# A change to a kernel

A Trainium2 kernel in raw Bass for eight cores. Each change is traced through the code before it is run; then its result is given, and at the end why.

## The inputs

From the reference program:

~~~python
kernel_name = 'mk_recurrent_d1_jaxref_1024_638c44'
def setup_inputs(seed: int = 0):
    np.random.seed(seed)
    _w = jnp.asarray
    def _L0_attn_setup():
        import jax, jax.numpy as jnp
        import numpy as np
        D_MODEL = 1024
        N_HEADS = 16
        def get_freqs(seq, n_dim):
            inv = 1.0 / 10000.0 ** (jnp.arange(0, n_dim, 2, dtype=jnp.float32) / n_dim)
            pos = jnp.arange(seq, dtype=jnp.float32)
            return pos[:, None] * inv[None, :]
        def rope(x, freq):
            xf = x.astype(jnp.float32)
            x1 = xf[..., 0::2]
            x2 = xf[..., 1::2]
            cos = jnp.cos(freq)[None, :, None, :]
            sin = jnp.sin(freq)[None, :, None, :]
            r1 = x1 * cos - x2 * sin
            r2 = x1 * sin + x2 * cos
            out = jnp.stack([r1, r2], axis=-1).reshape(x.shape)
            return out.astype(x.dtype)
        key = jax.random.key(seed)
        k1, k2, k3, k4, k5 = jax.random.split(key, 5)
        batch, seq = (2, 2048)
        x = jax.random.normal(k1, (batch, seq, D_MODEL), dtype=jnp.float16)
        scale = jnp.float16(0.02)
        qw = jax.random.normal(k2, (D_MODEL, D_MODEL), dtype=jnp.float16) * scale
        kw = jax.random.normal(k3, (D_MODEL, D_MODEL), dtype=jnp.float16) * scale
        vw = jax.random.normal(k4, (D_MODEL, D_MODEL), dtype=jnp.float16) * scale
        ow = jax.random.normal(k5, (D_MODEL, D_MODEL), dtype=jnp.float16) * scale
        return {'x': x, 'qw': qw, 'kw': kw, 'vw': vw, 'ow': ow}
    _L0_attn_in = _L0_attn_setup()
    def _L0_ffn_setup():
        import jax, jax.numpy as jnp
        import numpy as np
        K = 2
        key = jax.random.key(seed)
        k1, k2, k3, k4 = jax.random.split(key, 4)
        B, S, D, E, O = (4, 2048, 1024, 8, 1024)
        x = jax.random.normal(k1, (B, S, D), dtype=jnp.float32)
        Wg = jax.random.normal(k2, (E, D), dtype=jnp.float32) * 0.02
        We = jax.random.normal(k3, (E, O, D), dtype=jnp.float32) * (1.0 / np.sqrt(D))
        be = jax.random.normal(k4, (E, O), dtype=jnp.float32) * 0.01
        return {'x': x, 'Wg': Wg, 'We': We, 'be': be}
    _L0_ffn_in = _L0_ffn_setup()
    _d = {
        "L0_attn_x": _L0_attn_in["x"],
        "L0_attn_qw": _L0_attn_in["qw"],
        "L0_attn_kw": _L0_attn_in["kw"],
        "L0_attn_vw": _L0_attn_in["vw"],
        "L0_attn_ow": _L0_attn_in["ow"],
        "L0_ffn_Wg": _L0_ffn_in["Wg"],
        "L0_ffn_We": _L0_ffn_in["We"],
        "L0_ffn_be": _L0_ffn_in["be"],
    }
    _x0 = _d["L0_attn_x"]
    _d["L0_attn_x"] = jax.random.normal(jax.random.fold_in(jax.random.key(seed), 1), (16, 2048, 1024), dtype=_x0.dtype)
    del _x0
    return _d
~~~

## The kernel

This version passes the check below. Parts that the changes do not touch are left out, as marked.

~~~python
import contextlib
import numpy as np
import concourse.bass as bass
import concourse.mybir as mybir
from concourse.bass_utils import run_bass_kernel_spmd
F32 = mybir.dt.float32
F16 = mybir.dt.float16
I32 = mybir.dt.int32
ALU = mybir.AluOpType
AF = mybir.ActivationFunctionType
AX = mybir.AxisListType
NCORE = 8
D = 1024
S = 2048
NSEQ = 2
T = NSEQ * S
NT = T // 128
NTS = S // 128
NH = 16
HD = 64
NCH = 8
NE = 8
NQG = 4
NG = T // 512
NSLOT = T * 2 // 128 + NE - 1
NROW = NSLOT * 128
EPS16 = float(np.float16(1e-5))
NHP = NH // 2
VP = 192
XG = 4
NGRP = (NSLOT + XG - 1) // XG
SC = 1.0 / 32.0
YR = 8
GA = 5
POOL_ADDS = 28
FRONT_TO = 100
OUT_FROM = 270
RAW = 7
LAST_TILES = 4
MOE_LEAD = 2 * XG
LEAD_PAIRS = 14
LEAD_PART = 0.6
W_LATE = [2 * c + 1 for c in range(NCH)]
LATE_AT = {(i, 0, NCH - 1): x for i, x in enumerate((3, 5, 11, 13, 15))}
MOE_SPLIT = (NSLOT // XG - 1) * XG
QK = [(g, pr) for g in range(GA) for pr in range(8)]
for _lo in (0, 4):
    QK += [(g, pr) for g in range(GA, NG) for pr in range(_lo, _lo + 4)]
USE = [8 * i for i in range(GA)] + [8 * GA + 4 * i for i in range(6)]
USE_OF = [max(u for u in range(len(USE)) if USE[u] <= gp) for gp in range(64)]
USE_LAST = [(USE + [64])[u + 1] - 1 for u in range(len(USE))]
SCATTER = (list(range(8)) + list(range(14, 20)) + list(range(8, 14))
           + list(range(20, NT)))
GATE_ORDER = (0, 1, 2, 4, 5, 6, 3, 7)
TURNS = {}
GATES = {}
def _turn(slot, pos, t, gated=True):
    TURNS.setdefault((slot, pos), []).append((t, gated))
    if gated:
        nxt = (slot, pos + 1) if pos < 15 else (slot + 1, 0)
        GATES.setdefault(nxt, []).append(t)
for _i in range(4):
    _turn(0, 10 + _i, 4 + _i)
# ... lines 64 to 73 left out
SUMS = {(0, 10): 0, (0, 15): 1, (1, 5): 2, (1, 10): 3, (1, 15): 4, (2, 7): 5,
        (2, 11): 6}
SCALE = {(0, 8): (4, 5), (0, 9): (6, 7), (0, 14): (8, 9), (0, 15): (10, 11),
# ... lines 77 to 79 left out
PIECES = {}
# ... lines 81 to 84 left out
STAT_ORDER = (2, 4, 5, 6, 3, 7)
ROOT = {(0, 12): 2, (1, 1): 4, (1, 6): 5, (1, 11): 6, (2, 0): 3, (2, 5): 7}
RC = {t: t + 1 for t in range(4)}
# ... lines 88 to 90 left out
TURN_SEQ = [(t, True) for t in range(4)]
# ... lines 92 to 94 left out
SCALE_SEQ = [0, 1, 2, 3]
# ... lines 96 to 98 left out
SCALED = {t: i + 1 for i, t in enumerate(SCALE_SEQ)}
GATE_SEQ = [t for g in GATE_ORDER for t in range(4 * g, 4 * g + 4)]
def first_col(qg, kc):
    return max(0, kc - 4 * qg) * 128
VISITS = ([(hu, (0, 1, 2, 3)) for hu in range(NHP)]
          + [(hu, (0, 1, 2)) for hu in range(NHP, 2 * NHP)]
          + [(hu, (3,)) for hu in range(NHP, 2 * NHP)])
STEPS = []
UNITS = []
VLAST = []
for _v, (_hu, _qgs) in enumerate(VISITS):
    for _qg in _qgs:
        _u = len(UNITS)
        _n0 = len(STEPS)
        for _kc in range(4 * _qg + 4):
            STEPS.append((_u, _v, _hu, _qg, _kc))
        UNITS.append((_v, _hu, _qg, _n0, len(STEPS) - 1))
    VLAST.append(len(STEPS) - 1)
N = len(STEPS)
NI = N // 2
DIAG = {n: i for i, n in enumerate(
    n for n in range(N) if STEPS[n][4] >= 4 * STEPS[n][3])}
VFIRST = [0] + [n + 1 for n in VLAST[:-1]]
def make_plan():
    front = []
    for t in range(4 * (GA + 1), NT):
        front.append(("tr", (t,)))
    front += [("wm", (0,)), ("wm", (1,))]
    def v_atoms(g):
        return [("v", (t, half, c)) for t in range(4 * g, 4 * g + 4)
                for half in range(2) for c in range(NCH)]
    def qk_atoms(gps):
        return [("qk", (gp, ab, c)) for gp in gps for ab in range(2)
                for c in range(NCH)]
# ... lines 133 to 135 left out
    front += qk_atoms(range(8 * GA + 12, 64))
    front.append(("fdone", 0))
    def m_unit(j, half):
        return [("moe", (j, half, c)) for c in range(NCH)]
    def o_unit(j, half):
        return [("o", (j, half, c)) for c in range(NCH)]
# ... lines 142 to 144 left out
    moe += [m_unit(j, 0) for j in range(MOE_SPLIT, NSLOT)]
    moe.append([("half0", 0)])
    moe += [m_unit(j, 1) for j in range(MOE_SPLIT, NSLOT)]
    moe.append([("begin", 0)])
    outs = [o_unit(j, half) for j in range(NT) for half in range(2)]
    g_units = [("g", (j, half)) for j in range(NT) for half in range(2)]
# ... lines 151 to 156 left out
    def load(n):
        w = 512 - first_col(STEPS[n][3], STEPS[n][4])
        act = 2 * w * 0.00083 + 0.07
        pe = 3 * w * 0.00042 + 0.05
        return act, pe
    act, pe = [], []
    for i in range(NI):
        a0, p0 = load(2 * i)
        a1, p1 = load(2 * i + 1)
        tail = i >= 2 and STEPS[2 * i - 2][0] != STEPS[2 * i - 3][0]
        act.append(a0 + a1 + (1.7 if tail else 0.0))
        pe.append(p0 + p1)
    quota = [0.0] * NI
    def spread(lo_i, hi_i, n):
        lo, hi = 0.0, 20.0
        for _ in range(60):
            lam = (lo + hi) / 2
            got = sum(max(0.0, (lam * act[i] - pe[i]) / 0.216)
                      for i in range(lo_i, hi_i))
            lo, hi = (lam, hi) if got < n else (lo, lam)
        for i in range(lo_i, hi_i):
            quota[i] = max(0.0, (lo * act[i] - pe[i]) / 0.216)
# ... lines 179 to 201 left out
    def try_aload(i):
        nonlocal a_next
        while ("half0" in seen and a_next < NG
               and (a_next < 2 or o_done >= 4 * (a_next - 2) + 3)
               and tb_done >= lastu[a_next]):
            plan.append(("aload", a_next))
            a_at[a_next] = i
            a_next += 1
    def try_gather(i):
        nonlocal y_next
        while ("begin" in seen and y_next < NT
               and (y_next < YR or (o_done >= y_next - YR
                                    and f_next > min(y_next - YR, RAW - 1)))):
            plan.append(("gather", y_next))
            y_ok[y_next] = i + (8 + y_next if y_next < YR else 6)
            y_next += 1
    def put(i, atom):
        nonlocal o_done
        kind, j = atom
        plan.append((kind, j))
        if kind in ("half0", "begin"):
            seen[kind] = i
            try_aload(i)
            try_gather(i)
        if kind == "g" and j[1] == 1:
            gated.append([j[0], 0, i])
        if kind == "o" and j[1:] == (1, NCH - 1):
            o_done = j[0]
            try_aload(i)
            try_gather(i)
    def ready(unit, i):
        if unit[0][0] != "o":
            return True
        j = unit[0][1][0]
        if j // 4 not in a_at or a_at[j // 4] > i - 4:
            return False
        return j < RAW or (f_next >= RAW and zs_at.get(j, i) < i)
    def choose(i):
        nonlocal g_last
        a_g = (len(gated) < 4 and g_units
               and y_ok.get(g_units[0][1][0], i + 1) <= i)
        other = units and ready(units[0], i)
        if a_g and not (g_last and other):
            g_last = True
            return [g_units.pop(0)]
        g_last = False
        return units.pop(0) if other else None
    def act_ops(i, most):
        nonlocal f_next
        done = 0
        for x in list(gated):
            k, stage, at = x
            if stage == 3:
                if at < i:
                    plan.append(("zs", k))
                    zs_at[k] = i
                    gated.remove(x)
            elif at < i or stage > 0:
                while x[1] < 3 and done < most:
                    plan.append(("act", (k, x[1])))
                    x[1], x[2] = x[1] + 1, i
                    done += 1
        if f_next < RAW and zs_at.get(f_next, i) < i and o_done >= f_next:
            plan.append(("fin", f_next))
            f_next += 1
            try_gather(i)
    for i in range(NI + 1):
        if i < NI:
            plan.append(("S", i))
        if due_x is not None:
            plan.append(("tailx", due_x))
            due_x = None
        act_ops(i, 3 if len(gated) > 2 else 2)
        if i < NI:
            credit += quota[i]
        while credit >= 1.0 and (units or open_) and i < NI:
            if not open_:
                open_ = choose(i) or []
                if not open_:
                    break
            atom = open_.pop(0)
            put(i, atom)
            if atom[0] == "fdone":
# ... lines 285 to 288 left out
        if i < NI and 2 * i in DIAG:
            plan.append(("cau", i))
        if i >= 1:
            plan.append(("pv", i - 1))
            n1 = 2 * i - 1
            u, v = STEPS[n1][0], STEPS[n1][1]
            for (d, ub) in [x for x in due_b if x[0] <= i]:
                plan.append(("tailb", ub))
                tb_done = ub
            due_b = [x for x in due_b if x[0] > i]
            try_aload(i)
            if UNITS[u][4] == n1:
                plan.append(("taila", u))
                due_x = u
                due_b.append((i + 2, u))
                if VLAST[v] == n1 and v + 2 < len(VISITS):
                    plan.append(("load", v + 2))
    plan.append(("tailx", due_x))
    for (d, ub) in due_b:
        plan.append(("tailb", ub))
        tb_done = ub
    try_aload(NI)
    k = NI + 1
    while units or open_:
        open_ = open_ or choose(k) or []
        if not open_:
# ... lines 315 to 317 left out
            continue
        put(k, open_.pop(0))
    return plan
def unit_of(kind, j):
    if kind in ("v", "qk", "moe", "o"):
        return (kind, j[0], j[1])
    if kind in ("tr", "wm"):
        return (kind, j[0], 0)
    if kind == "g":
        return (kind, j[0], j[1])
    return None
PLAN = make_plan()
UID = {}
for _kind, _j in PLAN:
    _u = unit_of(_kind, _j)
    if _u is not None and _u not in UID:
        UID[_u] = len(UID)
MOE_N = {}
# ... lines 336 to 338 left out
def bank(*u):
    return UID[u] % 2, UID[u] // 2
def build_nc():
    nc = bass.Bass("TRN2", target_bir_lowering=False)
    x_h = nc.dram_tensor("x_c", [T, D], F16, kind="ExternalInput").ap()
    qw_h = nc.dram_tensor("qw", [D, D], F16, kind="ExternalInput").ap()
    kw_h = nc.dram_tensor("kw", [D, D], F16, kind="ExternalInput").ap()
    vw_h = nc.dram_tensor("vw", [D, D], F16, kind="ExternalInput").ap()
    ow_h = nc.dram_tensor("ow", [D, D], F16, kind="ExternalInput").ap()
    wg_h = nc.dram_tensor("wg", [NE, D], F32, kind="ExternalInput").ap()
    we_h = nc.dram_tensor("we", [16, 128, NE * 512], F32,
                          kind="ExternalInput").ap()
    be_h = nc.dram_tensor("be", [NE, D], F32, kind="ExternalInput").ap()
    rope_h = nc.dram_tensor("c_rope", [4, 128, 1536], F32,
                            kind="ExternalInput").ap()
    tri_h = nc.dram_tensor("c_tri", [128, 128], F16, kind="ExternalInput").ap()
    idn_h = nc.dram_tensor("c_idn", [128, 128], F16, kind="ExternalInput").ap()
    rc_h = nc.dram_tensor("c_rt", [128, 9 + NSLOT], F32,
                          kind="ExternalInput").ap()
    out_h = nc.dram_tensor("out_c", [T, D], F32, kind="ExternalOutput").ap()
    we16 = nc.dram_tensor("we16", [16, 128, NE * 512], F16,
                          kind="Internal").ap()
    q_sp = nc.dram_tensor("q_sp", [NSEQ, 4, 2, 128, S], F16,
                          kind="Internal").ap()
    k_sp = nc.dram_tensor("k_sp", [NSEQ, 4, 2, 128, S], F16,
                          kind="Internal").ap()
    v_sp = nc.dram_tensor("v_sp", [NSEQ, NHP, 128, NTS, VP], F16,
                          kind="Internal").ap()
    at_sp = nc.dram_tensor("at_sp", [NSEQ, D, S], F16, kind="Internal").ap()
    wmT_sp = nc.dram_tensor("wmT_sp", [NE, T], F16, kind="Internal").ap()
    xs_sp = nc.dram_tensor("xs_sp", [NROW, D], F16, kind="Internal").ap()
    sl_sp = nc.dram_tensor("sl_sp", [NROW, 8], F32, kind="Internal").ap()
    y_sp = nc.dram_tensor("y_sp", [NROW, D], F32, kind="Internal").ap()
    ctx = contextlib.ExitStack()
    with ctx:
        sbt = lambda name, shape, dt: ctx.enter_context(
            nc.sbuf_tensor(name, shape, dt))[:]
        AR = sbt("AR", [128, 102400], F16)
        ar0 = nc.sbuf_base - 204800
        def c16(off, cols):
            return AR[:, off // 2:off // 2 + cols]
        def c32(off, cols):
            return AR[:, off // 2:off // 2 + 2 * cols].bitcast(F32)
# ... lines 382 to 423 left out
        aT = [c16(32768 + 8192 * i, 4096) for i in range(2)]
        xt = [c16(106496 + 2048 * i, 1024) for i in range(4)]
        ot = [c32(114688 + 4096 * i, 1024) for i in range(3)]
        wmT2 = c16(139264, T)[0:8, :]
        raw = ([c32(16384 + 4096 * i, 1024) for i in range(4)]
# ... lines 429 to 466 left out
        PA = ctx.enter_context(nc.psum_tensor("PA", [128, 1024], F32))[:]
        PB = ctx.enter_context(nc.psum_tensor("PB", [128, 1024], F32))[:]
        PV2 = ctx.enter_context(nc.psum_tensor("PV2", [128, 1024], F32))[:]
        PC6 = ctx.enter_context(nc.psum_tensor("PC6", [128, 512], F32))[:]
        PC7 = ctx.enter_context(nc.psum_tensor("PC7", [128, 512], F32))[:]
# ... lines 472 to 474 left out
        one = lambda n: ctx.enter_context(nc.semaphore(n))
# ... lines 476 to 500 left out
        sxs, sys_, sy = ring("sxs", 2), ring("sys", 4), ring("sy", YR)
        s_fin = one("s_fin")
        saT, sxt, so = ring("saT", 2), ring("sxt", 4), ring("so", 3)
        s_sc, s_ex, s_cau, s_pv, s_pve = (one("s_sc"), one("s_ex"),
                                          one("s_cau"), one("s_pv"),
                                          one("s_pve"))
        s_ln, s_rb, s_att = one("s_ln"), one("s_rb"), one("s_att")
        s_cmb, s_sig, s_zs, s_ot = (one("s_cmb"), ring("s_sig", 3),
                                    one("s_zs"), one("s_ot"))
        s_mm, s_ev = ring("s_mm", 2), ring("s_ev", 2)
        d3 = lambda a: a.rearrange("q (t e) -> q t e", e=8)
# ... lines 512 to 517 left out
        def xnT_of(t):
            g = t // 4
            b = 2 if g == 6 else (0 if g == 7 else g % 2)
            return xnT[b].rearrange("p (c n) -> p c n", c=NCH)[
                :, :, (t % 4) * 128:(t % 4 + 1) * 128]
        def lhs_of(t, c):
            g = t // 4
            b = 2 if g == 6 else (0 if g == 7 else g % 2)
            return xnT[b][:, c * 512 + (t % 4) * 128:
                          c * 512 + (t % 4 + 1) * 128]
        def rhs_of(g, c):
            b = 2 if g == 6 else (0 if g == 7 else g % 2)
            return xnT[b][:, c * 512:(c + 1) * 512]
        def ev(e, *u):
            b, k = bank(*u)
            e.wait_ge(s_ev[b], k + 1)
        def sync_prog(e):
# ... lines 535 to 576 left out
            for kind, j in PLAN:
# ... lines 578 to 635 left out
                elif kind == "half0":
# ... lines 637 to 640 left out
                    for t in range(4):
                        e.dma_start(xt[t][:, :], x_h[rows(t), :]
                                    ).then_inc(sxt[t], 16)
                elif ((kind == "o" and j[1:] == (1, NCH - 1)
                       and j[0] >= RAW) or kind == "fin"):
                    t = j if kind == "fin" else j[0]
                    e.wait_ge(s_ot, t + 1)
                    e.dma_start(out_h[rows(t), :], ot[t % 3][:, :]
                                ).then_inc(so[t % 3], 16)
                    if t + 4 < NT:
                        e.dma_start(xt[t % 4][:, :], x_h[rows(t + 4), :]
                                    ).then_inc(sxt[t % 4], 16)
            for i in range(3):
                e.wait_ge(so[i], 16 * ((NT - i + 2) // 3))
        def load_x(e, g):
            e.dma_start(
                xn[:, 4 * g * D:4 * (g + 1) * D].rearrange(
                    "p (t d) -> p t d", t=4),
                x_h[512 * g:512 * (g + 1), :].rearrange(
                    "(t p) d -> p t d", p=128)).then_inc(sxg[g], 16)
        def load_tab(e, u):
            if u >= 2:
                e.wait_ge(s_add, USE_LAST[u - 2] + 1)
            e.dma_start(tab[u % 2][:, :], rope_h[QK[USE[u]][0] % 4, :, :]
                        ).then_inc(stab[u % 2], 16)
        def store_v(e, g):
            s, tg = g // 4, g % 4
            e.dma_start(
                v_sp[s, :, :, 4 * tg:4 * tg + 4, :].rearrange(
                    "h p t w -> p h (t w)"),
                vt.rearrange("q (h w) -> q h w", h=NHP)).then_inc(svs, 16)
        def store_qk(e, gp):
            g, pr = QK[gp]
            s, tg, jj = g // 4, g % 4, pr % 4
            sp = q_sp if pr < 4 else k_sp
            e.wait_ge(s_add, gp + 1)
            e.dma_start(
                sp[s, jj, :, :, tg * 512:(tg + 1) * 512
                   ].rearrange("r p n -> p r n"),
                stg[gp % 3].rearrange("p (r n) -> p r n", r=2)
            ).then_inc(sst[gp % 3], 16)
# ... lines 682 to 698 left out
        def load_xs(e, g):
            n = min(XG * 128, NROW - g * XG * 128)
            r0 = g * XG * 128
            e.dma_start(
                xsT[g % 2].rearrange("k (c n) -> k c n", c=NCH)[:, :, 0:n],
                xs_sp[r0:r0 + n, :], transpose=True).then_inc(sxs[g % 2], 16)
        def load_a(e, gi):
            b, s, tg = gi % 2, gi // 4, gi % 4
            last = max(u for u, un in enumerate(UNITS)
                       if un[1] // NHP == s and un[2] == tg)
            for p in range(2):
                e.wait_ge(sat[p], 16 * len(range(p, last + 1, 2)))
            if gi >= 2:
                ev(e, "o", 4 * (gi - 2) + 3, 0)
                ev(e, "o", 4 * (gi - 2) + 3, 1)
            e.dma_start(aT[b].rearrange("k (c q) -> k c q", c=NCH),
                        at_sp[s, :, tg * 512:(tg + 1) * 512].rearrange(
                            "(c k) q -> k c q", k=128)
                        ).then_inc(saT[b], 16)
        def gpsimd_prog(e):
# ... lines 719 to 722 left out
            def pool_add(gp):
                r2 = rot[gp % 2]
                if gp >= 3:
                    e.wait_ge(sst[gp % 3], 16 * (gp // 3))
                e.tensor_add(stg[gp % 3][:, :], r2[:, 0:1024],
                             r2[:, 1024:2048]).then_inc(s_add)
# ... lines 729 to 731 left out
                if gp == 2:
                    n = NSLOT - 64
                    e.dma_start(
                        xs_sp[64 * 128:NROW, :].rearrange(
                            "(i p) d -> p i d", p=128),
                        zer.unsqueeze(1).broadcast_to([128, n, D])
                    ).then_inc(szf, 16)
                    sl3 = sl_sp.rearrange("(p i) k -> p (i k)", p=128)
                    for h in range(2):
                        e.dma_start(sl3[:, 4 * NSLOT * h:4 * NSLOT * (h + 1)],
                                    zer.bitcast(F32)[:, 0:4 * NSLOT]
                                    ).then_inc(szd, 16)
                if gp >= 4 and gp % 3 == 1:
                    x = W_LATE[(gp - 4) // 3]
                    e.dma_start(we16[x, :, :], we_h[x, :, :],
                                max_dma_last_dim=4096).then_inc(scast, 16)
            bound = e.to_reg(NROW - 1)
            def zero_tails():
                e.wait_ge(s_zix, 1)
                for x in range(NE):
                    e.indirect_dma_start(
                        out=xs_sp[:, :],
                        out_offset=bass.IndirectOffsetOnAxis(
                            ap=zidx[:, x:x + 1], axis=0),
                        in_=zer[:, :], in_offset=None,
                        bounds_check=bound, oob_is_err=False
                    ).then_inc(szt, 16)
            e.wait_ge(s_pos, 1)
            e.wait_ge(szf, 16)
            for k, t in enumerate(SCATTER):
                for pi in (pos1i, pos2i):
                    e.indirect_dma_start(
                        out=xs_sp[:, :],
                        out_offset=bass.IndirectOffsetOnAxis(
                            ap=pi[:, t:t + 1], axis=0),
                        in_=xtile(t), in_offset=None,
                        bounds_check=bound, oob_is_err=False
                    ).then_inc(ssc[k // 4], 16)
                if k == 7:
                    zero_tails()
            def cast_in(x):
                e.dma_start(wcol[x][:, :], we_h[x, :, :],
                            max_dma_last_dim=4096).then_inc(swe2, 16)
            def gather(t):
                r = t % YR
                if t >= YR:
                    u = t - YR
                    if u < RAW:
                        e.wait_ge(s_fin, u + 1)
                    else:
                        ev(e, "o", u, 0)
                        ev(e, "o", u, 1)
                for pi, yb in ((pos1i, y1b), (pos2i, y2b)):
                    e.indirect_dma_start(
                        out=yb[r][:, :], out_offset=None, in_=y_sp[:, :],
                        in_offset=bass.IndirectOffsetOnAxis(
                            ap=pi[:, t:t + 1], axis=0),
                        bounds_check=bound, oob_is_err=False
                    ).then_inc(sy[r], 16)
            def send_weights(t):
                for q, wp in enumerate((w1p, w2p)):
                    e.indirect_dma_start(
                        out=sl_sp[:, :],
                        out_offset=bass.IndirectOffsetOnAxis(
                            ap=wp[:, t:t + 1], axis=0),
                        in_=meta[:, 2 * t + q:2 * t + q + 8],
                        in_offset=None,
                        bounds_check=bound, oob_is_err=False
                    ).then_inc(ssl[q], 16)
            def late_in(x):
                e.dma_start(wcol[x][:, :], we16[x, :, :]).then_inc(swe, 16)
            def residual(t):
                e.wait_ge(sxt[t % 4], 16 * (t // 4 + 1))
                e.tensor_add(ot[t % 3][:, :], ot[t % 3][:, :],
                             xt[t % 4][:, :]).then_inc(s_ot)
            for kind, j in PLAN:
                if kind == "qk" and j[1:] == (1, NCH - 1):
                    gp = j[0]
                    ev(e, "qk", gp, 0)
                    ev(e, "qk", gp, 1)
                    if 8 * GA < gp <= 8 * GA + 8:
                        for t in range(4 * (gp - 8 * GA - 1),
                                       4 * (gp - 8 * GA)):
                            send_weights(t)
                    if gp == 8 * GA:
                        e.wait_ge(ssc[5], 128)
                        e.wait_ge(s_tev, len(TURN_SEQ))
                        cast_in(0)
                        e.wait_ge(s_meta, 1)
                        e.wait_ge(szd, 32)
                    elif gp == 8 * GA + 2:
                        e.wait_ge(ssc[6], 128)
                        ev(e, "tr", 26, 0)
                        ev(e, "tr", 27, 0)
                        cast_in(2)
                    elif gp == 8 * GA + 4:
                        e.wait_ge(ssc[7], 128)
                        ev(e, "tr", 30, 0)
                        ev(e, "tr", 31, 0)
                        cast_in(4)
                    elif gp == 8 * GA + 8:
                        ev(e, "v", 31, 0)
                        ev(e, "v", 31, 1)
                        cast_in(6)
                        cast_in(8)
                    elif gp == 8 * GA + 11:
                        e.wait_ge(svs, 16 * NG)
                        cast_in(10)
                        cast_in(12)
                        cast_in(14)
                    elif gp == 8 * GA + 15:
                        e.wait_ge(scast, 128)
                        late_in(7)
                    elif gp == 8 * GA + 19:
                        late_in(9)
                elif kind == "fdone":
                    e.wait_ge(s_add, 64)
                    for i in range(3):
                        e.wait_ge(sst[i], 16 * len(range(i, 64, 3)))
                    late_in(1)
                elif kind == "moe" and j in LATE_AT:
                    ev(e, "moe", j[0], 0)
                    late_in(LATE_AT[j])
                elif kind == "half0":
                    ev(e, "moe", NSLOT - 1, 0)
                    e.dma_start(owS.rearrange("k (c n) -> k c n", c=NCH),
                                ow_h.rearrange("(c k) n -> k c n", k=128)
                                ).then_inc(sow, 16)
                elif kind == "begin":
                    ev(e, "moe", NSLOT - 1, 1)
                    for i in range(4):
                        e.wait_ge(sys_[i], 16 * len(range(i, 2 * NSLOT, 4)))
                elif kind == "aload":
                    load_a(e, j)
                elif kind == "gather":
                    gather(j)
                elif kind == "fin":
                    e.wait_ge(s_fin, j + 1)
                    residual(j)
                elif (kind == "o" and j[1:] == (1, NCH - 1)
                        and j[0] >= RAW):
                    ev(e, "o", j[0], 0)
                    ev(e, "o", j[0], 1)
                    residual(j[0])
        def vector_prog(e):
            e.memset(ones16[:, :], 1.0).then_inc(s_one)
            nb = [0]
            def bn(ins):
                ins.then_inc(s_bn)
                nb[0] += 1
            def tile_stats(t):
                for h in range(2):
                    o = 12 * (t % 4) + 6 * h
                    bn(e.bn_stats(bst[:, o:o + 6],
                                  xtile(t)[:, 512 * h:512 * h + 512]))
            def centre(lo, hi):
                e.wait_ge(s_bn, nb[0])
                for t in range(lo, hi):
                    o = 12 * (t % 4)
                    bn(e.bn_aggr(mv[:, 2 * t:2 * t + 2], bst[:, o:o + 12]))
                e.wait_ge(s_bn, nb[0])
                bn(e.tensor_copy(mvh[:, 2 * lo:2 * hi], mv[:, 2 * lo:2 * hi]))
                e.wait_ge(s_bn, nb[0])
                mk = mvh.rearrange("p (t k) -> p k t", k=2)[:, :, lo:hi]
                bn(e.tensor_scalar(mneg[:, lo:hi], mk[:, 0, :], -1.0, None,
                                   op0=ALU.mult))
                e.tensor_scalar(s16[:, lo:hi], mk[:, 1, :], EPS16, None,
                                op0=ALU.add).then_inc(s_s16)
                e.wait_ge(s_bn, nb[0])
                for t in range(lo, hi):
                    e.tensor_scalar(xtile(t), xtile(t), mneg[:, t:t + 1],
                                    None, op0=ALU.add).then_inc(s_xc)
            def invert(lo, hi):
                e.wait_ge(s_sqr, RC[lo])
                e.reciprocal(rcp[:, lo:hi], r16[:, lo:hi]).then_inc(s_rc)
            def pieces():
                for g in STAT_ORDER:
                    e.wait_ge(sxg[g], 16)
                    for t in range(4 * g, 4 * g + 4):
                        tile_stats(t)
                        yield
                    centre(4 * g, 4 * g + 4)
                    yield
                    invert(4 * g, 4 * g + 4)
            def gate_sum(q):
                g = GATE_ORDER[q]
                e.wait_ge(s_gate, 4 * (q + 1))
                e.tensor_reduce(
                    lgall[:, 32 * g:32 * g + 32].rearrange(
                        "p (t e) -> p t e", e=8),
                    PC7[:, 0:96].rearrange("p (t s e) -> p t e s", t=4, s=3),
                    axis=AX.X, op=ALU.add).then_inc(s_gev)
            def turned_by(gp, ab, PG):
                src = PG.unsqueeze(1).broadcast_to([128, 2, 512])
                tb = tab[USE_OF[gp] % 2].rearrange("p (k n) -> p k n", k=3)
                ro = rot[gp % 2][:, 1024 * ab:1024 * ab + 1024].rearrange(
                    "p (k n) -> p k n", k=2)
                return e.tensor_mul(ro, src, tb[:, 1 - ab:3 - ab, :])
            def new_use(gp):
                u = USE_OF[gp]
                if gp == USE[u]:
                    e.wait_ge(stab[u % 2], 16 * (u // 2 + 1))
                if gp >= 2:
                    e.wait_ge(s_add, gp - 1)
            def rope_add(gp):
                if gp >= 3:
                    e.wait_ge(sst[gp % 3], 16 * (gp // 3))
                if gp == POOL_ADDS:
                    e.wait_ge(s_add, POOL_ADDS)
                e.tensor_add(stg[gp % 3][:, :], rot[gp % 2][:, 0:1024],
                             rot[gp % 2][:, 1024:2048]).then_inc(s_add)
            def rope(gp):
                PG = PA if gp % 2 == 0 else PB
                new_use(gp)
                for ab in range(2):
                    e.wait_ge(s_qk, 2 * gp + ab + 1)
                    turned_by(gp, ab, PG[:, 512 * ab:512 * ab + 512]
                              ).then_inc(s_rope)
                if gp - 1 >= POOL_ADDS:
                    e.wait_ge(s_rope, 2 * gp)
                    rope_add(gp - 1)
# ... lines 953 to 976 left out
            def done(ins):
                ins.then_inc(s_rv)
                nv[0] += 1
# ... lines 980 to 997 left out
            def choose():
                e.wait_ge(s_gev, NG)
                e.wait_ge(srt, 16)
                top(lgall[:, :], oh1, v1a, edt)
                e.wait_ge(s_rv, nv[0])
                done(e.scalar_tensor_tensor(
                    l2a[:, :], oh1, -1e30, lgall[:, :], op0=ALU.mult,
                    op1=ALU.add))
                top(l2a[:, :], oh2, v2a, dent)
                e.wait_ge(s_rv, nv[0])
                e.tensor_sub(dst[:, :], v2a[:, :], v1a[:, :])
                e.tensor_add(msk16[:, :], oh1, oh2).then_inc(s_msk)
# ... lines 1010 to 1081 left out
                e.wait_ge(s_rv, nv[0])
                e.tensor_copy(eidx[0:1, 0:NSLOT], rts[0:1, 0:NSLOT]
                              ).then_inc(s_route)
            def weigh():
                e.wait_ge(s_edt, 1)
                e.tensor_scalar(dent[:, :], edt[:, :], 1.0, None, op0=ALU.add
                                ).then_inc(s_w)
                e.wait_ge(s_w, 1)
                e.reciprocal(w1t[:, :], dent[:, :]).then_inc(s_w)
                e.wait_ge(s_w, 2)
                e.tensor_mul(w2t[:, :], edt[:, :], w1t[:, :]).then_inc(s_w)
                e.tensor_copy(w116[:, :], w1t[:, :]).then_inc(s_w)
                e.wait_ge(s_w, 4)
                e.tensor_copy(w216[:, :], w2t[:, :]).then_inc(s_w)
                e.tensor_copy(w132[:, :], w116[:, :]).then_inc(s_w)
                e.wait_ge(s_w, 6)
                e.tensor_copy(w232[:, :], w216[:, :]).then_inc(s_w)
                e.tensor_tensor(d3(wm32[:, :]), d3(oh1), bc(w132[:, :]),
                                op=ALU.mult).then_inc(s_w)
                e.wait_ge(s_w, 8)
                e.tensor_tensor(d3(l2a[:, :]), d3(oh2), bc(w232[:, :]),
                                op=ALU.mult).then_inc(s_w)
                e.wait_ge(s_w, 9)
                e.tensor_add(wm16[:, :], wm32[:, :], l2a[:, :]
                             ).then_inc(s_wm)
                done(e.memset(meta[:, 2 * NT:2 * NT + 8], 0.0))
                mt = meta[:, 0:2 * NT].rearrange("p (t q) -> p t q", q=2)
                for q, (pi, wp, ww) in enumerate(((pos1i, w1p, w132),
                                                  (pos2i, w2p, w232))):
                    e.wait_ge(s_rv, nv[0])
                    done(e.tensor_copy(mt[:, :, q], ww[:, :]))
                    done(e.tensor_single_scalar(wp[:, :], pi[:, :], 7,
                                                op=ALU.logical_shift_right))
                    done(e.tensor_copy(w1t[:, :], pi[:, :]))
                    e.wait_ge(s_rv, nv[0])
                    done(e.tensor_copy(w2t[:, :], wp[:, :]))
                    done(e.tensor_scalar(w1t[:, :], w1t[:, :],
                                         float(NSLOT), None, op0=ALU.mult))
                    e.wait_ge(s_rv, nv[0])
                    done(e.scalar_tensor_tensor(
                        w1t[:, :], w2t[:, :], float(1 - 128 * NSLOT),
                        w1t[:, :], op0=ALU.mult, op1=ALU.add))
                    e.wait_ge(s_rv, nv[0])
                    if q == 0:
                        done(e.tensor_copy(wp[:, :], w1t[:, :]))
                    else:
                        e.tensor_copy(wp[:, :], w1t[:, :]).then_inc(s_meta)
            stat = pieces()
            for slot in range(GA):
                for p in range(16):
                    if p >= 8:
                        rope(8 * slot + p - 8)
                    if PIECES.get((slot, p)):
                        next(stat, None)
                    if (slot, p) in SUMS:
                        gate_sum(SUMS[(slot, p)])
                    if (slot, p) == (3, 1):
                        gate_sum(7)
                        choose()
                    elif (slot, p) == (3, 7):
                        place()
                    elif (slot, p) == (4, 1):
                        weigh()
            e.wait_ge(s_rope, 16 * GA)
            rope_add(8 * GA - 1)
            e.wait_ge(stri, 16)
            e.tensor_scalar(cap[:, :], tri[:, :], 65504.0, None,
                            op0=ALU.mult).then_inc(s_cap)
            for i in range(2, 4):
                e.wait_ge(ssc[i], 128)
            e.wait_ge(s_cap, 1)
            for kind, j in PLAN:
                if kind == "tr":
                    t = j[0]
                    b, k = bank("tr", t, 0)
                    e.wait_ge(s_mm[b], k + 1)
                    e.tensor_copy(xnT_of(t), (t6, t7)[b].rearrange(
                        "p (c n) -> p c n", c=NCH)).then_inc(s_ev[b])
                elif kind == "v" and j[2] == NCH - 1:
                    t, half = j[0], j[1]
                    b, k = bank("v", t, half)
                    if half == 0 and t % 4 == 0:
                        e.wait_ge(svs, 16 * (t // 4))
                    e.wait_ge(s_mm[b], k + 1)
                    e.tensor_copy(
                        vt5[:, 4 * half:4 * half + 4, t % 4, 0:3:2, :],
                        PCs[b].rearrange("q (h a d) -> q h a d", h=4, a=2)
                    ).then_inc(s_ev[b])
                elif kind == "qk" and j[2] == NCH - 1:
                    gp, ab = j[0], j[1]
                    b, k = bank("qk", gp, ab)
                    if ab == 0:
                        new_use(gp)
                    e.wait_ge(s_mm[b], k + 1)
                    turned_by(gp, ab, PCs[b]).then_inc(s_ev[b])
                    if ab == 1:
                        ev(e, "qk", gp, 0)
                        ev(e, "qk", gp, 1)
                        rope_add(gp)
                        if gp == 8 * GA + 13:
                            e.wait_ge(s_slot, 16)
                            e.tensor_copy(wsl[:, :], slt.rearrange(
                                "p (i k) -> p i k", k=8)[:, :, 0]
                                ).then_inc(s_wsl)
                elif kind == "wm":
                    hf = j[0]
                    b, k = bank("wm", hf, 0)
                    e.wait_ge(s_mm[b], k + 1)
                    e.tensor_copy(wmTs[:, 128 * hf:128 * hf + 128],
                                  (t6, t7)[b][:, 0:128]).then_inc(s_ev[b])
                elif kind == "taila":
                    ua, last = j % 2, UNITS[j][4]
                    e.wait_ge(s_pv, last + 1)
                    if j >= 2:
                        e.wait_ge(s_att, j - 1)
                    e.tensor_copy(at2[ua][0:64, :], PV2[0:64, 0:512])
                    e.tensor_copy(at2[ua][64:128, :], PV2[64:128, 512:1024]
                                  ).then_inc(s_pve)
                elif kind == "tailb":
                    ua = j % 2
                    e.wait_ge(s_pve, j + 1)
                    e.wait_ge(s_rb, j + 1)
                    if j >= 2:
                        e.wait_ge(sat[ua], 16 * (j // 2))
                    e.tensor_mul(att[ua][:, :], at2[ua][:, :], rb[:, :]
                                 ).then_inc(s_att)
                elif kind == "cau":
                    for n in (2 * j, 2 * j + 1):
                        w0 = first_col(STEPS[n][3], STEPS[n][4])
                        e.wait_ge(s_ex, n + 1)
                        eb = pair(expb[n % 4], w0, w0 + 128)
                        e.tensor_tensor(
                            eb, eb, cap.unsqueeze(1).broadcast_to(
                                [128, 2, 128]), op=ALU.min).then_inc(s_cau)
                elif kind == "moe" and j[2] == NCH - 1:
                    t, half = j[0], j[1]
                    b, k = bank("moe", t, half)
                    n = MOE_N[(t, half)]
                    if n == 0:
                        e.wait_ge(s_add, 64)
                        e.wait_ge(s_wsl, 1)
                    if n >= 4:
                        e.wait_ge(sys_[n % 4], 16 * (n // 4))
                    e.wait_ge(s_mm[b], k + 1)
                    e.tensor_scalar(ysb[n % 4][:, :], PCs[b][:, :],
                                    wsl[:, t:t + 1], None, op0=ALU.mult
                                    ).then_inc(s_ev[b])
                elif kind == "g":
                    t, half = j
                    b, k = bank("g", t, half)
                    r = t % YR
                    hs = slice(half * 512, half * 512 + 512)
                    if half == 0:
                        e.wait_ge(sy[r], 32 * (t // YR + 1))
                    e.wait_ge(s_mm[b], k + 1)
                    e.tensor_add(y1b[r][:, hs], PCs[b][:, :], y1b[r][:, hs]
                                 ).then_inc(s_ev[b])
                    if half == 1:
                        ev(e, "g", t, 0)
                        ev(e, "g", t, 1)
                        e.tensor_add(y1b[r][:, :], y1b[r][:, :],
                                     y2b[r][:, :]).then_inc(s_cmb)
                elif kind == "zs":
                    r = j % YR
                    e.wait_ge(s_sig[2], j + 1)
                    e.tensor_mul(y1b[r][:, :], y1b[r][:, :], y2b[r][:, :]
                                 ).then_inc(s_zs)
                elif kind == "o" and j[2] == NCH - 1:
                    t, half = j[0], j[1]
                    b, k = bank("o", t, half)
                    hs = slice(half * 512, half * 512 + 512)
                    if t < RAW:
                        e.wait_ge(s_mm[b], k + 1)
                        e.tensor_copy(raw[t][:, hs], PCs[b][:, :]
                                      ).then_inc(s_ev[b])
                        continue
                    if half == 0:
                        e.wait_ge(s_zs, t + 1)
                        e.wait_ge(so[t % 3], 16 * (t // 3))
                    e.wait_ge(s_mm[b], k + 1)
                    e.tensor_mul(ot[t % 3][:, hs], PCs[b][:, :],
                                 y1b[t % YR][:, hs]).then_inc(s_ev[b])
                elif kind == "fin":
                    e.wait_ge(s_zs, j + 1)
                    ev(e, "o", j, 0)
                    ev(e, "o", j, 1)
                    if j >= 3:
                        e.wait_ge(so[j % 3], 16 * (j // 3))
                    e.tensor_mul(ot[j % 3][:, :], raw[j][:, :],
                                 y1b[j][:, :]).then_inc(s_fin)
        def scalar_prog(e):
            XC = {t: i + 1 for i, t in enumerate(
                list(range(8)) + [t for g in STAT_ORDER
                                  for t in range(4 * g, 4 * g + 4)])}
            def root(lo, hi):
                e.wait_ge(s_s16, RC[lo])
                e.activation(r16[:, lo:hi], s16[:, lo:hi], AF.Sqrt
                             ).then_inc(s_sqr)
            def scale(t):
                e.wait_ge(s_xc, XC[t])
                e.wait_ge(s_rc, RC[t])
                e.activation(xtile(t), xtile(t), AF.Copy,
                             scale=rcp[:, t:t + 1]).then_inc(s_xn)
            ti = [0]
            def turned():
                t, gated = TURN_SEQ[ti[0]]
                ti[0] += 1
                e.wait_ge(s_tp, ti[0])
                src = t6.rearrange("p (c n) -> p c n", c=NCH)
                if t < 16 or not gated:
                    e.copy(xnT_of(t), src).then_inc(s_tev)
                else:
                    e.copy(pgb.rearrange("p (c n) -> p c n", c=NCH), src
                           ).then_inc(s_tev)
            def v_out(i):
                g, tt, half = i // 8, (i // 2) % 4, i % 2
                e.wait_ge(s_v, i + 1)
                if i == 0:
                    e.wait_ge(s_von, 1)
                if g >= 1 and i % 8 == 0:
                    e.wait_ge(svs, 16 * g)
                e.copy(vt5[:, 4 * half:4 * half + 4, tt, 0:3:2, :],
                       PV2[:, 512 * half:512 * half + 512].rearrange(
                           "q (h a d) -> q h a d", h=4, a=2)
                       ).then_inc(s_vev)
            e.wait_ge(s_one, 1)
            e.activation(warm[:, :], ones16[:, 0:4], AF.Sqrt)
            root(0, 1)
            scale(0)
            root(1, 2)
            turned()
            scale(1)
            root(2, 3)
            turned()
            v_out(0)
            v_out(1)
            scale(2)
            root(3, 4)
            turned()
            v_out(2)
            v_out(3)
            scale(3)
            turned()
            for i in range(4, 8):
                v_out(i)
            root(4, 8)
            e.wait_ge(s_wgp, 1)
            e.copy(wgT[:, :], t7[:, 0:192]).then_inc(s_wgt)
            for slot in range(GA):
                for p in range(16):
                    if p < 8 and slot > 0:
                        v_out(8 * slot + p)
                    for _ in TURNS.get((slot, p), []):
                        turned()
                    if (slot, p) in ROOT:
                        g = ROOT[(slot, p)]
                        root(4 * g, 4 * g + 4)
                    for t in SCALE.get((slot, p), ()):
                        scale(t)
                    if (slot, p) == (3, 8):
                        e.wait_ge(s_msk, 1)
                        e.activation(edt[:, :], dst[:, :], AF.Exp
                                     ).then_inc(s_edt)
            e.wait_ge(ssc[2], 128)
            for kind, j in PLAN:
                if kind == "S":
                    for n in (2 * j, 2 * j + 1):
                        u, v, hu, qg, kc = STEPS[n]
                        w0 = first_col(qg, kc)
                        PS = PA if n % 2 == 0 else PB
# ... lines 1352 to 1389 left out
        def tensor_prog(e):
            ti = [0]
            turn_no = {}
            def turn():
                t, gated = TURN_SEQ[ti[0]]
                ti[0] += 1
                turn_no[(t, gated)] = ti[0]
                e.wait_ge(s_xn, SCALED[t])
                if ti[0] >= 2:
                    e.wait_ge(s_tev, ti[0] - 1)
                for c in range(NCH):
                    mi = e.transpose(t6[:, c * 128:(c + 1) * 128],
                                     xtile(t)[:, c * 128:(c + 1) * 128],
                                     idn[:, :])
                mi.then_inc(s_tp)
# ... lines 1405 to 1418 left out
            def v_half(t, half):
                if t >= 1:
                    e.wait_ge(s_vev, 2 * t + half - 1)
                for c in range(NCH):
                    mi = e.matmul(
                        PV2[:, 512 * half:512 * half + 512], lhs_of(t, c),
                        vwS[:, c * D + 512 * half:c * D + 512 * half + 512],
                        start=(c == 0), stop=(c == NCH - 1))
                mi.then_inc(s_v)
            def qk_mm(gp, ab, c, out):
                g, pr = QK[gp]
                W = qwS if pr < 4 else kwS
                col = (2 * (pr % 4) + ab) * 128
                return e.matmul(
                    out, W[:, c * D + col:c * D + col + 128], rhs_of(g, c),
                    start=(c == 0), stop=(c == NCH - 1))
# ... lines 1435 to 1456 left out
            for slot in range(GA):
                for p in range(16):
                    if p < 8 and slot > 0:
                        v_half(4 * slot + p // 2, p % 2)
                    elif p >= 8:
# ... lines 1462 to 1467 left out
                        PG = PA if gp % 2 == 0 else PB
# ... lines 1469 to 1498 left out
            def unit(kind, a, half):
                b, k = bank(kind, a, half)
                if k > 0:
                    e.wait_ge(s_ev[b], k)
                elif b == 0:
                    e.wait_ge(s_tev, len(TURN_SEQ))
                else:
                    e.wait_ge(s_zix, 1)
                return b
            reg = rv = None
            for kind, j in PLAN:
                if kind == "S":
# ... lines 1511 to 1515 left out
                    for n in (2 * j, 2 * j + 1):
                        kc = STEPS[n][4]
                        w0 = first_col(qg, kc)
                        PS = PA if n % 2 == 0 else PB
# ... lines 1520 to 1531 left out
                        mi.then_inc(s_sc)
                elif kind == "pv":
                    for n in (2 * j, 2 * j + 1):
                        u, v, hu, qg, kc = STEPS[n]
# ... lines 1536 to 1658 left out
_CACHE = {}
def _constants():
# ... lines 1661 to 1664 left out
    fr = np.tile(inv, 4)[:, None] * pos[None, :]
# ... lines 1666 to 1677 left out
def kernel(L0_attn_x, L0_attn_qw, L0_attn_kw, L0_attn_vw, L0_attn_ow,
# ... lines 1679 to 1688 left out
    def split(w):
        return np.ascontiguousarray(
            w.reshape(D, 4, 4, 32, 2).transpose(0, 1, 4, 2, 3)).reshape(D, D)
# ... lines 1692 to 1697 left out
    for i in range(NCORE):
        in_maps.append({
            "x_c": np.ascontiguousarray(
                x[2 * i:2 * i + 2].reshape(T, D)),
# ... lines 1702 to 1708 left out
    return out.reshape(16, S, D).astype(np.float32, copy=False)
~~~

## The check

Each version is built for the chip and then run in the instruction-level simulator with its race detector on. The run must end, and the outputs must be finite and agree with the reference within bounds. A version can fail by a data race, a semaphore race, a deadlock, NaN or inf, wrong values, a read of memory that it has not written, or a refusal by the build. The simulator fills memory that was never written with NaN and refuses most reads of bytes that still belong to an earlier tile.

## Change 1, to the kernel above

~~~diff
--- before.py
+++ after.py
@@ -800,10 +800,6 @@
                     ).then_inc(ssl[q], 16)
             def late_in(x):
                 e.dma_start(wcol[x][:, :], we16[x, :, :]).then_inc(swe, 16)
-            def residual(t):
-                e.wait_ge(sxt[t % 4], 16 * (t // 4 + 1))
-                e.tensor_add(ot[t % 3][:, :], ot[t % 3][:, :],
-                             xt[t % 4][:, :]).then_inc(s_ot)
             for kind, j in PLAN:
                 if kind == "qk" and j[1:] == (1, NCH - 1):
                     gp = j[0]
@@ -865,14 +861,6 @@
                     load_a(e, j)
                 elif kind == "gather":
                     gather(j)
-                elif kind == "fin":
-                    e.wait_ge(s_fin, j + 1)
-                    residual(j)
-                elif (kind == "o" and j[1:] == (1, NCH - 1)
-                        and j[0] >= RAW):
-                    ev(e, "o", j[0], 0)
-                    ev(e, "o", j[0], 1)
-                    residual(j[0])
         def vector_prog(e):
             e.memset(ones16[:, :], 1.0).then_inc(s_one)
             nb = [0]
@@ -1150,7 +1138,17 @@
             for i in range(2, 4):
                 e.wait_ge(ssc[i], 128)
             e.wait_ge(s_cap, 1)
+            def residual(t):
+                if t >= RAW:
+                    ev(e, "o", t, 0)
+                    ev(e, "o", t, 1)
+                e.wait_ge(sxt[t % 4], 16 * (t // 4 + 1))
+                e.tensor_add(ot[t % 3][:, :], ot[t % 3][:, :],
+                             xt[t % 4][:, :]).then_inc(s_ot)
+            owed = []
             for kind, j in PLAN:
+                if owed and kind in ("pv", "zs", "fin", "S"):
+                    residual(owed.pop())
                 if kind == "tr":
                     t = j[0]
                     b, k = bank("tr", t, 0)
@@ -1261,6 +1259,8 @@
                     e.wait_ge(s_mm[b], k + 1)
                     e.tensor_mul(ot[t % 3][:, hs], PCs[b][:, :],
                                  y1b[t % YR][:, hs]).then_inc(s_ev[b])
+                    if half == 1:
+                        owed.append(t)
                 elif kind == "fin":
                     e.wait_ge(s_zs, j + 1)
                     ev(e, "o", j, 0)
@@ -1269,6 +1269,10 @@
                         e.wait_ge(so[j % 3], 16 * (j // 3))
                     e.tensor_mul(ot[j % 3][:, :], raw[j][:, :],
                                  y1b[j][:, :]).then_inc(s_fin)
+                    e.wait_ge(s_fin, j + 1)
+                    residual(j)
+            if owed:
+                residual(owed.pop())
         def scalar_prog(e):
             XC = {t: i + 1 for i, t in enumerate(
                 list(range(8)) + [t for g in STAT_ORDER
~~~

### Trace

**Step 1. Hunks in order.**
- Hunk 1, `gpsimd_prog`: drops `residual(t)`, with its wait on `sxt[t % 4]`, its add into `ot[t % 3]` and its increment of `s_ot`.
- Hunk 2, Pool's PLAN loop: drops the "fin" branch (wait `s_fin`) and the "o" branch (two `ev` waits).
- Hunk 3, `vector_prog`: defines `residual` there, adds `owed = []`, and pops one entry when a "pv", "zs", "fin" or "S" item arrives.
- Hunk 4: appends `t` to `owed` after the second half of "o" for t >= RAW.
- Hunk 5: "fin" waits on `s_fin` and calls `residual(j)`. After the loop, `if owed:` pops one entry.
- No buffer, bank or semaphore is added.

**Step 2. Operands.** `ot` and `xt` are SBUF views on 128 partitions, F32 and F16, with output into F32 `ot`. The Vector engine takes two SBUF tensors, both starting at partition 0, so the start-quadrant hazard has no ground. Names: `RAW`, `ev`, `sxt`, `s_ot` all exist at `build_nc` scope. Legal.

**Step 3. Removed Pool waits.** Pool loses waits on `s_fin` and `ev(e, "o", ...)`. Does a later Pool access lean on them? `gather(t)` for t >= 8 carries its own `s_fin, u + 1` or `ev` pair, and `load_a` has its own `sat` and `ev` waits. These cover the shown reuse of `y1b`, `y2b` and `aT`.

**Step 4. The "fin" path, j = 0, 3, 6.** Vector multiplies into `ot[j % 3]`, increments `s_fin`, waits `s_fin, j + 1`, then adds.
- The same-engine read after write is therefore held by a semaphore, which the Trainium skill (VectorE page) says the DRAIN alone does not provide.
- `sxt[j % 4]` at `16 * (j // 4 + 1)`: tiles 0 to 3 are loaded at "half0", and tile t + 4 after sync's store of t. For j = 6 that load follows fin 2.
- At j = 3 `so[0]` must reach 16, from the store of tile 0, which needs `s_ot` 1, already given by `residual(0)`.

No cycle here. `ready` holds "o" for j >= RAW until `f_next >= RAW`, so `owed` is empty through all the fins.

**Step 5. Middle trip: tile 12 inside the main loop.** Is `owed` drained before the next tile? Each pass i emits `("S", i)` and, for i >= 1, `("pv", i - 1)`, so there are two drains per pass. One "o" tile is 16 atoms, paid from `quota`. The quota builder is partly left out, but the formula `(lam * act - pe) / 0.216` gives a few atoms per pass, so tile 12 is normally drained before tile 13 ends. `residual(12)` waits both `ev` counts, so the multiplies have finished. Ordered, and `s_ot` rises in tile order.

**Step 6. Where can drains stop?** After `for i in range(NI + 1)` the plan holds "tailx", "tailb" and possibly "aload", then `while units or open_:`. That loop puts atoms with no "S" and no "pv". "fin" is spent. Only "zs" can drain there, and "zs" comes only from `act_ops`. Lines 315 to 317, in the branch where nothing could be chosen, are left out; `act_ops` may be called there, but the printed successful path is only `put(k, open_.pop(0))`.

**Step 7. Which "o" tiles must fall in that tail?** Tiles 28 to 31 have j // 4 = 7 and need `a_at[7]`, set by `try_aload` when `tb_done >= lastu[7]`. The definition of `lastu` is left out, but `load_a` computes the same bound: the last unit with s = 1 and qg = 3. VISITS ends with `(hu, (3,)) for hu in range(NHP, 2 * NHP)`, so that is the very last unit. Its "tailb" is written after the main loop, just before `try_aload(NI)`. Hence `a_at[7] = NI`, and `a_at[j // 4] > i - 4` refuses tiles 28 to 31 until k = NI + 4. All four run in the tail.

**Step 8. Does a "zs" separate them?** `try_gather` lets tile y go when `o_done >= y - 8`: tile 28 at o_done 20, 29 at 21, 30 at 22, 31 at 23, with a delay of 6 passes. A "g" unit is a single atom, and `choose` favours it unless the last pick was "g" and an "o" is ready. So "g" for 28 and 29 runs while tiles 22 to 27 are still being multiplied, and their "zs" follows a few passes later. Whether by k = NI + 4 those two are past "zs", and 30 and 31 too, depends on the quota. If they all are, `choose` returns o(28,0), o(28,1), o(29,0), o(29,1) with no failure to choose between them, at most "g" atoms in between. "g" is not among the draining kinds.

**Step 9. Run the tail on Vector.** With no "zs" among the four and `owed` empty before them: after o(28,1), `owed = [28]`; after o(29,1), `owed = [28, 29]`; after o(30,1), `owed = [28, 29, 30]`. Then o(31,0) runs `e.wait_ge(so[t % 3], 16 * (t // 3))`, that is `so[1] >= 160`. Slot 1 holds tiles 1, 4, ..., 25, 28, so 160 needs the store of tile 28. Sync issues it after `e.wait_ge(s_ot, t + 1)` with t = 28, so 29. `s_ot` stands at 28, because `residual(28)` is still in `owed`, later in Vector's own in-order queue. Vector waits for sync and sync waits for Vector.

**Step 10. If a stray "zs" fell among the four.** One "zs" pops one entry, and `owed.pop()` takes the newest: 29 before 28. That would raise `s_ot` to 29 and let sync store `ot[1]` of tile 28 without its residual, while `residual(28)` could still be pending. Even with no such trap, the final `if owed:` is not a loop. With two or more left, `s_ot` ends below 32, sync's last wait on `s_ot` never passes, and the closing `so` waits follow it. Passing needs a "zs" between every neighbouring pair of 28 to 31, which looks unlikely.

**Step 11. Other edges.** `residual(28)` would need `sxt[0]` at 128, from the load issued after the store of tile 24, already earlier in the plan. The deferral itself therefore adds no missing input; the shortage is only in drains.

**Step 12. Weighing.** The fin path and the main loop hold. The tail can defer residuals past the wait that depends on them. The queue cycle at o(31,0) is the expected first fault; an early store of tile 28 is possible only if a "zs" lands in the middle, and rests on unseen plan lines. The forecast is a hang near the end of the run.

Verdict before the run: it deadlocks (chance of passing: 9 in 100).

### Result

The version failed with a data race.

~~~text
RaceCondition: Single-core race (core 0)
READ(AR) without proper synchronization with prior op WRITE(AR) which is DVE instruction #1201, but this READ is only synchronized with DVE instructions through #1200. The current op is SDMA packets on HWDGE queue of SP (qSPDynamicHW) engines 0,1,2,3,4,5,6,7,8,9,10,11,12,13,14,15 (#586 on engine 0).
Prior Instruction I-2870 : DVE TensorTensor out=[dt.float32@AR_set+29696:[[51200, 128], [1, 1024]]] in=[dt.float32@AR_set+29696:[[51200, 128], [1, 1024]], dt.float16@AR_set+56320:[[102400, 128], [1, 1024]]] op=AluOpType.add  update:S[s_ot]++1
Current Instruction I-18724 :  SP DMACopy out=[dt.float32@out_c_set+2490368:[[1024, 128], [1, 1024]]] in=[dt.float32@AR_set+29696:[[51200, 128], [1, 1024]]] queue=qSPDynamicHW mode=Copy oob_is_err=True cce_op=AluOpType.bypass single_packet=False ant_dge_precooked=True  update:S[so1]+=16
~~~

## Trying a fix

Step 10's newest-first pop, at tiles 20 and 19: output offset 2490368 is row 2432, tile 19; 29696 is `ot[1]`. An earlier `s_ot` increment, DVE #1200, releases sync before add #1201. Draining `owed` before each next tile keeps one entry, also curing step 9's cycle.

~~~diff
--- before.py
+++ after.py
@@ -1255,4 +1255,6 @@
                         continue
                     if half == 0:
+                        if owed:
+                            residual(owed.pop())
                         e.wait_ge(s_zs, t + 1)
                         e.wait_ge(so[t % 3], 16 * (t // 3))
~~~

Every first half of tile t + 1 now flushes tile t, so `s_ot` rises in tile order and the final `if owed:` meets only tile 31. The flush needs `sxt`, fed after the store of tile t - 4, which earlier residuals release. The residual is never later than before the patch, so a new cycle looks unlikely. The remaining risk is a left-out sync or tensor wait. Chance of passing: 90 in 100.

The patched version passed the check.

The pass confirms that flushing `owed` before each next tile's first half is enough. It does not show where each residual ran, and the patched version was not run on a chip. The patch cures the fault and keeps the move to the Vector engine, giving up only deferral past that point. Tile 20, and the reading of DVE #1200 as an `s_ot` increment, are inferred from the code: the message names neither.

## Why change 1 failed

The rule comes from the code: a counting wait says how many increments came, not whose. Before the change Pool ran each residual at its own tile's "fin" or last "o" item, so the count named the tile. With one entry at most in `owed`, it does so again.

A chip could be harmed. Nothing orders the DMA after the add, so tile 19 can leave without all of its residual.

The trace in hindsight. Step 5 went wrong. From "a few atoms per pass" it held that one tile "is normally drained before tile 13 ends", and closed the main loop as ordered. The printed lines leave room for more. `credit += quota[i]` carries over when `choose` yields nothing and the loop reaches `break`, so, unless a left-out line resets it, a blocked output can later burst. The quota also gains 1.7 in `act` at a tail: a full-width pair with a tail reaches 17 atoms, enough to end one tile and all of the next, once `lam` is about 1.43, if each atom costs one credit (that line is left out) and no "g" falls between. No bound on `owed` was shown. Step 12 repeated the error when it said that the main loop holds.

Step 10 did see the early store, but confined it to tiles 28 to 31, and step 12 ranked it below the hang. Tile 19 lay outside that range.

The hang of step 9, if the plan has it, was not seen: the race stopped the version first. The patched version does not have it, since the first half of tile 29 pays tile 28 before `o(31,0)` waits.

To carry over. When work is deferred into a list and its completion is counted by one semaphore that another engine reads as a tile number, check that the list is drained oldest first or never holds two entries, and bound its length from the code rather than from a typical rate.
